# Retiming of the start-up phase: x preparation, routing, scatter, weight loading and slot clearing for the first sections

A Trainium2 kernel in raw Bass, reviewed for correctness before it was run.

## The reference

~~~python
import numpy as np
import jax
import jax.numpy as jnp
def _softmax(x, axis=-1):
    return jax.nn.softmax(x, axis=axis)
def _gelu(x):
    return jax.nn.gelu(x, approximate=True)
def _silu(x):
    return jax.nn.silu(x)
def _sigmoid(x):
    return jax.nn.sigmoid(x)
def _layernorm(x, axis=-1, eps=1e-05):
    m = jnp.mean(x, axis=axis, keepdims=True)
    v = jnp.var(x, axis=axis, keepdims=True)
    return (x - m) / jnp.sqrt(v + eps)
def _scatter_add(tgt, idx, src, axis=0):
    return tgt.at[idx].add(src)
def _segment_sum(src, seg, n):
    return jax.ops.segment_sum(src, seg, n)
kernel_name = 'mk_cond_resid_d2_seqx_r4_e851e7'
def setup_inputs(seed: int=0):
    np.random.seed(seed)
    _w = jnp.asarray
    def _rec_inputs():
        import jax
        import jax.numpy as jnp
        _rk = jax.random.key(seed)
        x = -0.0002928 + 1 * jax.random.normal(jax.random.fold_in(_rk, 1), (32, 256, 256), jnp.float32)
        _lenS = 256 - jax.random.randint(jax.random.fold_in(_rk, 7), (32,), 0, max(1, 256 // 4) + 1, jnp.int32)
        _lenS2 = 256 - jax.random.randint(jax.random.fold_in(_rk, 8), (32,), 0, max(1, 256 // 4) + 1, jnp.int32)
        cond_1024 = 0.0061147 + 1.02565 * jax.random.normal(jax.random.fold_in(_rk, 11), (32, 256), jnp.float32)
        return (x, cond_1024)
    x, cond_1024 = _rec_inputs()
    def _L0_cond_setup():
        import jax, jax.numpy as jnp
        import numpy as np
        D, HS, HE, E, K = (256, 512, 256, 8, 2)
        B, T = (4, 256)
        N_SHARED = 1
        key = jax.random.key(seed)
        ks = jax.random.split(key, 9)
        g = lambda k, shape, s: jax.random.normal(k, shape, jnp.float32) * s
        return {'x': g(ks[0], (B, T, D), 1.0), 't_emb': g(ks[1], (B, D), 1.0), 'router_W': g(ks[2], (2 * D, E), 0.01), 'router_bias': jnp.zeros((E,), jnp.float32), 'w1': g(ks[3], (D, HS), 0.02), 'w3': g(ks[4], (D, HS), 0.02), 'w2': g(ks[5], (HS, D), 0.02), 'W1e': g(ks[6], (E, D, HE), 0.02), 'W2e': g(ks[7], (E, HE, D), 0.02)}
    _L0_cond_all = _L0_cond_setup()
    _L0_cond_in = {k: v for k, v in _L0_cond_all.items() if k in ('router_W', 'router_bias', 'w1', 'w3', 'w2', 'W1e', 'W2e')}
    del _L0_cond_all
    def _L1_cond_setup():
        import jax, jax.numpy as jnp
        import numpy as np
        LATENT = 256
        key = jax.random.key(seed)
        k1, k2, k3, k4 = jax.random.split(key, 4)
        B, T, D = (64, 128, LATENT)
        h_t = jax.random.normal(k1, (B, D), dtype=jnp.float32)
        z = jax.random.normal(k2, (B, T, D), dtype=jnp.float32)
        bound = 1.0 / np.sqrt(2 * D)
        W = jax.random.uniform(k3, (D, 2 * D), minval=-bound, maxval=bound, dtype=jnp.float32)
        b = jax.random.uniform(k4, (D,), minval=-bound, maxval=bound, dtype=jnp.float32)
        alpha = jnp.full((D,), 0.1, dtype=jnp.float32)
        return {'h_t': h_t, 'z': z, 'W': W, 'b': b, 'alpha': alpha}
    _L1_cond_all = _L1_cond_setup()
    _L1_cond_in = {k: v for k, v in _L1_cond_all.items() if k in ('W', 'b', 'alpha')}
    del _L1_cond_all
    return {'x': x, 'cond_1024': cond_1024, 'L0_cond_router_W': _L0_cond_in['router_W'], 'L0_cond_router_bias': _L0_cond_in['router_bias'], 'L0_cond_w1': _L0_cond_in['w1'], 'L0_cond_w3': _L0_cond_in['w3'], 'L0_cond_w2': _L0_cond_in['w2'], 'L0_cond_W1e': _L0_cond_in['W1e'], 'L0_cond_W2e': _L0_cond_in['W2e'], 'L1_cond_W': _L1_cond_in['W'], 'L1_cond_b': _L1_cond_in['b'], 'L1_cond_alpha': _L1_cond_in['alpha']}
def reference(x, cond_1024, L0_cond_router_W, L0_cond_router_bias, L0_cond_w1, L0_cond_w3, L0_cond_w2, L0_cond_W1e, L0_cond_W2e, L1_cond_W, L1_cond_b, L1_cond_alpha):
    import jax
    import jax.numpy as jnp
    def _L0_cond_ref(x, t_emb, router_W, router_bias, w1, w3, w2, W1e, W2e):
        import jax, jax.numpy as jnp
        import numpy as np
        D, HS, HE, E, K = (256, 512, 256, 8, 2)
        B, T = (4, 256)
        N_SHARED = 1
        Bb, Tt, C = x.shape
        xf = x.reshape(-1, C)
        tf = jnp.broadcast_to(t_emb[:, None, :], (Bb, Tt, C)).reshape(-1, C)
        N = xf.shape[0]
        shared = jax.nn.silu(xf @ w1) * (xf @ w3) @ w2
        s = jax.nn.sigmoid((jnp.concatenate([xf, tf], axis=-1) @ router_W).astype(jnp.float32))
        sel_scores = s + router_bias
        _, topk_idx = jax.lax.top_k(sel_scores, K)
        s_sel = jnp.take_along_axis(s, topk_idx, axis=1)
        denom = s_sel.sum(axis=1, keepdims=True)
        gates = jnp.where(denom > 1e-09, s_sel / (denom + 1e-09), 1.0 / K).astype(x.dtype)
        combine = jnp.zeros((N, E), x.dtype).at[jnp.arange(N)[:, None], topk_idx].add(gates)
        h = jax.nn.gelu(jnp.einsum('nc,ech->enh', xf, W1e), approximate=False)
        y = jnp.einsum('enh,ehc->enc', h, W2e)
        routed = jnp.einsum('ne,enc->nc', combine, y)
        return ((shared + routed) / (N_SHARED + K)).reshape(Bb, Tt, C)
    def _L1_cond_ref(h_t, z, W, b, alpha):
        import jax, jax.numpy as jnp
        import numpy as np
        LATENT = 256
        D = h_t.shape[-1]
        Wh = W[:, :D]
        Wz = W[:, D:]
        leak = 1.0 - alpha
        def step(h, z_t):
            gate = jax.nn.sigmoid(h @ Wh.T + z_t @ Wz.T + b)
            h_new = jnp.tanh(h * leak + gate * z_t)
            return (h_new, h_new)
        _, hs = jax.lax.scan(step, h_t, jnp.swapaxes(z, 0, 1))
        return jnp.swapaxes(hs, 0, 1)
    x = x + _L0_cond_ref(x, cond_1024, L0_cond_router_W, L0_cond_router_bias, L0_cond_w1, L0_cond_w3, L0_cond_w2, L0_cond_W1e, L0_cond_W2e)
    x = x + _L1_cond_ref(cond_1024, x, L1_cond_W, L1_cond_b, L1_cond_alpha)
    return x
_drawn_inputs = setup_inputs
def setup_inputs(seed=0):
    import zlib
    import numpy as np
    out = dict(_drawn_inputs(seed))
    spreads = {'L0_cond_router_bias': (0.0, 0.548), 'L1_cond_alpha': (0.10000000149011612, 0.6)}
    factors = {'L0_cond_router_W': 7.679,
     'L0_cond_w1': 7.038,
     'L0_cond_w3': 6.938,
     'L0_cond_w2': 6.949,
     'L0_cond_W1e': 4.391,
     'L0_cond_W2e': 4.18,
     'L1_cond_b': 47.419}
    for name, (base, spread) in spreads.items():
        noise = np.random.default_rng([zlib.crc32(name.encode()), seed]).standard_normal(out[name].shape)
        drawn = base * np.exp(spread * noise) if base else spread * noise
        out[name] = jnp.asarray(drawn.astype(out[name].dtype))
    for name, factor in factors.items():
        out[name] = (out[name] * factor).astype(out[name].dtype)
    return out
~~~

## The kernel before

This version passed the check below.

Parts that the change does not touch are left out, as marked.

~~~python
from contextlib import ExitStack
from itertools import count
import concourse.bass as bass
from concourse import mybir
F32 = mybir.dt.float32
F16 = mybir.dt.float16
I32 = mybir.dt.int32
ALU = mybir.AluOpType
ACT = mybir.ActivationFunctionType
AX_X = mybir.AxisListType.X
P = 128
TOPK = 2
N_SHARED = 1
EXPERT, SHARED, DRAIN = "expert", "shared", "drain"
SECTIONS = (8,8,12,12,12,12)
GROUP = 4
N_DRAIN = 10
DOWN_LAG = 2
class Unit:
    def __init__(self, i, kind, n, k, nth):
        self.i, self.kind, self.n, self.k, self.nth = i, kind, n, k, nth
NS = len(SECTIONS)
PAIRS = [_j + 4 for _j in SECTIONS]
TILE0 = [sum(SECTIONS[:_n]) for _n in range(NS + 1)]
PAIR0 = [sum(PAIRS[:_n]) for _n in range(NS + 1)]
UNITS = []
START = []
FIRST_PAIR = []
FIRST_SHARED = []
for _n in range(NS):
    START.append(len(UNITS))
    for _kind in (EXPERT, SHARED) if _n > 0 else (SHARED, EXPERT):
        if _kind == EXPERT:
            FIRST_PAIR.append(len(UNITS))
            for _k in range(PAIRS[_n]):
                UNITS.append(Unit(len(UNITS), EXPERT, _n, _k, PAIR0[_n] + _k))
        else:
            FIRST_SHARED += range(len(UNITS), len(UNITS) + SECTIONS[_n], GROUP)
            for _k in range(SECTIONS[_n]):
                UNITS.append(Unit(len(UNITS), SHARED, _n, _k, TILE0[_n] + _k))
START.append(len(UNITS))
N_UNITS = len(UNITS)
UNITS += [Unit(N_UNITS + _k, DRAIN, NS, _k, _k) for _k in range(N_DRAIN)]
def section_of(tile):
    return max(n for n in range(NS) if TILE0[n] <= tile)
N_GROUPS = TILE0[NS] // GROUP
EARLY = SECTIONS[0] // GROUP
FINISH = [START[1] + 7 + 5 * _q if _q < EARLY else FIRST_SHARED[_q] + GROUP for _q in range(N_GROUPS)]
PREP_UNIT = {}
for _n in range(NS):
    for _q in range(TILE0[_n] // GROUP, TILE0[_n + 1] // GROUP):
        PREP_UNIT[_q] = -1 if _n < 2 else max(START[_n - 1] - 2 * (TILE0[_n + 1] // GROUP - _q), 0)
LOGITS_UNIT = [-3, 2] + [START[_n - 1] + 1 for _n in range(2, NS)]
NEXT_LEAD = 5
SCATTER_AT, GATHER_AT = [], []
for _n in range(NS):
    _first = LOGITS_UNIT[_n] + 7
    _end = START[_n] - 5
    SCATTER_AT.append([2 + max(_j // 2, _j - 3) if _n == 0 else _first + min(_j, _j * max(_end - _first, 1) // SECTIONS[_n]) for _j in range(SECTIONS[_n])])
    _first = FIRST_PAIR[_n] + PAIRS[_n]
    GATHER_AT.append([_first + _j + (2 if _n == 0 else 1) for _j in range(SECTIONS[_n])])
STEP, FILL = "step", "fill"
GATE, STATE = "gate", "state"
MIX, REST = "mix", "rest"
Z = "z"
OUT_AT = {
    41: 0, 45: 1, 51: 2, 57: 3, 62: 4, 66: 5, 71: 6, 75: 7, 78: 8, 82: 9, 86: 10, 90: 11, 94: 12, 99: 13, 103: 14,
    106: 15, 110: 16, 114: 17, 118: 18, 122: 19, 126: 20, 130: 21, 135: 22, 139: 23, 143: 24, 147: 25, 152: 26,
    156: 27, 157: 28, 158: 29, 159: 30, 160: 31,
}
PE_AT = {
# ... lines 72 to 139 left out
ACT_AT = {
# ... lines 141 to 258 left out
DVE_AT = {
# ... lines 260 to 364 left out
    (157, 5): ((REST, 236), (MIX, 237), (REST, 237), (MIX, 238), (REST, 238), (MIX, 239), (REST, 239), (MIX, 240),),
    (157, 6): ((REST, 240),), (157, 8): ((MIX, 241), (REST, 241), (MIX, 242),), (158, 4): ((REST, 242),),
    (158, 5): ((MIX, 243),), (158, 6): ((REST, 243),), (158, 7): ((MIX, 244),),
    (158, 8): ((REST, 244), (MIX, 245), (REST, 245), (MIX, 246),), (159, 1): ((REST, 246),),
    (159, 4): ((MIX, 247), (REST, 247), (MIX, 248), (REST, 248), (MIX, 249), (REST, 249), (MIX, 250), (REST, 250),),
    (159, 5): ((MIX, 251),), (159, 6): ((REST, 251),), (159, 9): ((MIX, 252),),
    (160, 3): ((REST, 252), (MIX, 253), (REST, 253), (MIX, 254), (REST, 254),), (160, 5): ((MIX, 255),),
    (160, 9): ((REST, 255),),
}
OUT, LOGITS, RANKS = "out", "logits", "ranks"
MISC = {_u + 1: (OUT, _c) for _u, _c in OUT_AT.items()}
for _n in range(NS):
    for _u, _what in ((0, LOGITS), (3 if _n == 0 else 4, RANKS)):
        _u += LOGITS_UNIT[_n]
        assert _u not in MISC, _u
        MISC[_u] = (_what, _n)
SPARE = [MISC[_u] for _u in sorted(MISC)]
TAKEN = 3.0e38
PAD = -3.0e38
FAR = 8192.0
N_ROUTER_CONST = 8
N_CONST = 18
N_ROUTE_LINKS = 11
MASK_LINK = 5
N_PLACE_LINKS = 11
SLOT_LINK = 10
OWNER_LINK = 9
def moe_gated_recurrence(nc, x, cond, router_w, router_b, w1, w3, w2, w1e, w2e, gate_w, gate_b, alpha, out):
    NB, T, C = x.shape
    E, _, HE = w1e.shape
    HS = w1.shape[1]
    KC = C // P
    TT = P // NB
    NJ = max(SECTIONS)
    TG = GROUP * TT
    G = TG * NB
    HALF = TG // 2
    COLS = KC * NB
    MID = HS // P
    NPAIR = max(PAIRS)
    NT = 2 * NPAIR
    NSTEP = T
    TS = 3 * HALF
    assert KC == 2 and HE == 2 * P and MID == 4 and E == 8 and TILE0[NS] * TT == T and GROUP == MID
    assert all(j % GROUP == 0 and (j * P * TOPK + E * (P - 1)) // P <= 2 * (j + 4) - 1 for j in SECTIONS)
    WUP = 64.0
    UP = 0.5 * WUP
    WDN = 64.0
    KEEP = 128.0
    HALVED = 0.5 / KEEP
    WSH = KEEP / (N_SHARED + TOPK)
    SHARE = 1.0 / ((N_SHARED + TOPK) * WDN)
    x_slots = [nc.dram_tensor(f"x_slots_{n}", [NT * P, 2 * C], F16).ap() for n in ("even", "odd")]
    y_slots = [nc.dram_tensor(f"y_slots_{n}", [NT * P, C], F32).ap() for n in ("even", "odd")]
    x_in = x.rearrange("b (q t j) c -> q b t (j c)", t=TT, j=GROUP)
    out_v = out.rearrange("b (a t j) c -> a b t (j c)", t=TT, j=2)
    with ExitStack() as ctx:
        def sb(name, shape, dt=F32):
            return ctx.enter_context(nc.sbuf_tensor(name, shape, dt))
        def sem(name):
            return ctx.enter_context(nc.semaphore(name))
        bank = [ctx.enter_context(nc.psum_tensor(f"bank{i}", [P, 512], F32)) for i in range(8)]
# ... lines 427 to 432 left out
        HL = ("high", "low")
# ... lines 434 to 453 left out
        NXT = 2
        x_tok = sb("x_tok", [P, NXT, GROUP, C])
        NXP = 4
        x_parts = sb("x_parts", [P, NXP, GROUP, 2, C], F16)
        NXS = max(a + b for a, b in zip(SECTIONS, SECTIONS[1:])) // GROUP
# ... lines 459 to 498 left out
        NIN = 4
        xe = sb("xe", [P, NIN, 2, KC, 2 * P], F16)
        full32 = sb("full32", [P, 2, 512])
        NR = 4
        hid = [sb(f"hid_{h}", [P, NR, 512], F16) for h in HL]
        NYS = 3
        y_pair = sb("y_pair", [P, NYS, 2 * C])
        NYG = 2 * GROUP
# ... lines 507 to 511 left out
        NZQ = 5
# ... lines 513 to 515 left out
        NZS = 4
# ... lines 517 to 523 left out
        NSTAGE = 4
        gb_hi, gb_lo, gb_lo2 = (zs[0][0:2, i].rearrange("p t k b -> p (t k b)")[:, 0:C] for i in range(3))
        NW = 4 * C
# ... lines 527 to 597 left out
        def released(eng, what, part):
# ... lines 599 to 606 left out
            else:
                eng.wait_ge(s_rk, part + 1)
        def turned(eng, q):
            eng.wait_ge(s_xs[q % NXP], (q // NXP + 1) * (16 * GROUP))
        def scattered(eng, n):
            eng.wait_ge(s_scat[n % 2], sum(SECTIONS[n % 2:n + 1:2]) * (16 * TOPK))
        def up_bank(u):
            return up_ps[u.k % 2]
        def shared_bank(u, i):
            return turn3[(2 * u.k + i) % 3]
        def down_bank(u):
            return down_ps if u.k % 2 == 0 else y_ps[1]
        def after_shared(eng, n, at):
            use = max(v for v in range(2 * SECTIONS[n]) if v % 3 == at)
            eng.wait_ge((s_su, s_prod)[use % 2], TILE0[n] + use // 2 + 1)
        def up_free(eng, u):
            if u.k >= 2 or u.n == 1:
                eng.wait_ge(s_hi, u.i - 1)
            else:
                after_shared(eng, max(u.n - 1, 0), u.k)
        def shared_free(eng, u, i):
            use = 2 * u.k + i
# ... lines 629 to 632 left out
            elif use == 2:
                eng.wait_ge(s_ev, PAIR0[u.n + 1] - 1)
            else:
                eng.wait_ge((s_su, s_prod)[(use - 3) % 2], TILE0[u.n] + (use - 3) // 2 + 1)
        def down_free(eng, u):
            if u.k >= 2 or u.n == 1:
                eng.wait_ge(s_ev, u.nth - 1)
            elif u.k == 0:
                after_shared(eng, max(u.n - 1, 0), 2)
            elif u.n == 0:
                eng.wait_ge(s_part, EARLY * KC)
            else:
                eng.wait_ge(s_z, TILE0[u.n] // GROUP * KC)
        CONV = [("w13", 0), ("w13", 1), ("w2", 0)]
        N_SHARED_CONV = len(CONV)
        N_ACT_LOADS = 2
        CONV += [("w1e", i) for i in range(4)] + [("w2e", i) for i in range(4)]
        CONV_SLOT = [-1] * NSTAGE + [0, 1, 2, 3, 4, 5, 6]
        CONSTANTS_AT, SETUP_AT = FIRST_PAIR[0] + 2, FIRST_PAIR[0] + 3
        def conv_parts(key):
            kind, i = key
            if kind == "w1e":
                k, m = divmod(i, 2)
                src = w1e[:, k * P:(k + 1) * P, m * P:(m + 1) * P].rearrange("e p h -> p e h")
                return src, [w[k][m][:].rearrange("p e h -> p (e h)") for w in w1e_s], 1, E, P
            if kind == "w2e":
                k, part = divmod(i, 2)
                some = slice(part * (E // 2), (part + 1) * (E // 2))
                src = w2e[some, k * P:(k + 1) * P, :].rearrange("e p c -> p e c")
                return src, [w[k][:, some].rearrange("p e c -> p (e c)") for w in w2e_s], 1, E // 2, C
            if kind == "w13":
                src, dst = (w1, w3)[i].rearrange("(k p) h -> p k h", p=P), [w[:, i] for w in w13_s]
                return src, [d.rearrange("p k h -> p (k h)") for d in dst], 1, KC, HS
            src, dst = w2.rearrange("(k p) h -> p k h", p=P), [w[:, :, :] for w in w2_s]
            return src, [d.rearrange("p k h -> p (k h)") for d in dst], 1, MID, C
        def conv_scale(n):
            return WSH if CONV[n][0] == "w2" else WUP
        def bcast(ap, J):
            return ap[:, 0:J].rearrange("p (j a) -> p j a", a=1).broadcast_to([P, J, E])
# ... lines 672 to 685 left out
            return zq[:, c // 2 % NZQ, (c % 2) * HALF:(c % 2 + 1) * HALF]
        block = ctx.enter_context(nc.Block())
        @block.sync
        def _(sp):
            def load_x(q):
                if q >= NXT:
                    sp.wait_ge(s_xlo, 2 * (q - NXT) + 2)
                sp.dma_start(x_tok[:, q % NXT].rearrange("p j c -> p (j c)"), x_in[q]).then_inc(s_x[q % NXT], 16)
            def load_res(q):
                if q > 0:
                    sp.wait_ge(s_r, q * GROUP)
                sp.dma_start(x_res[:].rearrange("p j c -> p (j c)"), x_in[q]).then_inc(s_res, 16)
            def turn_x(q):
                if q >= NXS:
                    sp.wait_ge(s_up, FIRST_SHARED[q - NXS] + MID)
                for i in range(2):
                    sp.wait_ge(s_xlo, 2 * q + i + 1)
                    for j in (2 * i, 2 * i + 1):
                        sp.dma_start_transpose(xs[:, q % NXS].rearrange("p h k s -> p (h k) s")[:, :, j * P:(j + 1) * P],
                                               x_parts[:, q % NXP, j].rearrange("p h c -> p (h c)")).then_inc(s_xs[q % NXP], 16)
            def load_weight(n):
                src, _, a, k, w = conv_parts(CONV[n])
                if n >= NSTAGE:
                    sp.wait_ge(s_conv, n - NSTAGE + 1)
                dst = stage[:, n % NSTAGE, 0:a * k * w]
                if a == 1:
                    sp.dma_start(dst.rearrange("p (k w) -> p k w", k=k), src).then_inc(s_stage[n % NSTAGE], 16)
                else:
                    sp.dma_start(dst.rearrange("p (a k w) -> p a k w", a=a, k=k), src
                                 ).then_inc(s_stage[n % NSTAGE], 16)
            def load_pair(n, p):
                nth = PAIR0[n] + p
                if nth >= NIN:
                    sp.wait_ge(s_up, unit_of(n, p - NIN) + 1 if p >= NIN else unit_of(n - 1, PAIRS[n - 1] + p - NIN) + 1)
                rows = P if p == PAIRS[n] - 1 else 2 * P
                sp.dma_start_transpose(xe[:, nth % NIN].rearrange("p h k s -> p (h k) s")[:, :, 0:rows],
                                       x_slots[n % 2][2 * p * P:2 * p * P + rows, :]).then_inc(s_xin[nth % NIN], 16)
            def first_pairs(n):
                scattered(sp, n)
                for p in range(NIN):
                    load_pair(n, p)
            def store(c):
                sp.wait_ge(s_otok, c + 1)
                sp.dma_start(out_v[c], o_tok[:, c % 2].rearrange("p j c -> p (j c)")).then_inc(s_out[c % 4], 16)
            def store_pair(u):
                sp.wait_ge(s_ev, u.nth + 1)
                n_rows = tiles_of(u) * P
                sp.dma_start(y_slots[u.n % 2][2 * u.k * P:2 * u.k * P + n_rows, :].rearrange("(i p) c -> p i c", p=P),
                             y_pair[:, u.nth % NYS, 0:tiles_of(u) * C].rearrange("p (i c) -> p i c", c=C)
                             ).then_inc(s_yw[u.nth % NYS], 16)
            def prepare(at):
                for q in range(N_GROUPS):
                    if PREP_UNIT[q] == at:
                        turn_x(q)
                        if q + NXT < N_GROUPS:
                            load_x(q + NXT)
            def body(u):
                for q in range(N_GROUPS):
                    if u.i == FINISH[q] - 2:
                        load_res(q)
                if u.kind == EXPERT and u.k + NIN < PAIRS[u.n]:
                    load_pair(u.n, u.k + NIN)
                elif u.kind == EXPERT and u.n == 0:
                    if u.k + NIN == PAIRS[0]:
                        scattered(sp, 1)
                    load_pair(1, u.k + NIN - PAIRS[0])
                prepare(u.i)
                done = units_at(u.i - DOWN_LAG, EXPERT)
                if done and (u.kind == EXPERT or u.k == 0):
                    store_pair(done)
                    if u.kind == SHARED:
                        store_pair(units_at(u.i - 1, EXPERT))
                if MISC.get(u.i, (None,))[0] == OUT:
                    store(MISC[u.i][1])
                for n in range(2, NS):
                    if u.i + NEXT_LEAD == FIRST_PAIR[n]:
                        first_pairs(n)
            for q in range(NXT):
                load_x(q)
            for q in range(TILE0[1] // GROUP):
                turn_x(q)
            load_weight(N_ACT_LOADS)
            for q in range(TILE0[1] // GROUP):
                load_x(q + NXT)
            for n in range(N_ACT_LOADS + 1, NSTAGE + 2):
                load_weight(n)
            for q in range(TILE0[1] // GROUP, N_GROUPS):
                if PREP_UNIT[q] < 0:
                    turn_x(q)
                    if q + NXT < N_GROUPS:
                        load_x(q + NXT)
            for n in range(NSTAGE + 2, len(CONV)):
                load_weight(n)
            for k in range(KC):
                sp.dma_start(al[:, k:k + 1], alpha.rearrange("(k p a) -> k p a", p=P, a=1)[k]).then_inc(s_small, 16)
            sp.dma_start(gb_in[:], gate_b.rearrange("(a c) -> a c", a=1).broadcast_to([2, C])).then_inc(s_small, 16)
            sp.dma_start(gw, gate_w.rearrange("(k p) c -> p k c", p=P)).then_inc(s_gw, 16)
            first_pairs(0)
            for u in UNITS:
                body(u)
            for part in range(4):
                sp.wait_ge(s_out[part], 16 * (NSTEP // HALF // 4))
        @block.gpsimd
        def _(pool):
# ... lines 790 to 793 left out
            nc.gpsimd.memset(ident_keep[:], 0.0).then_inc(s_ident, 1)
            pool.wait_ge(s_ident, 3)
            nc.gpsimd.affine_select(out=ident[:], in_=ident[:], compare_op=ALU.not_equal, fill=1.0,
                                    base=0, pattern=[[-1, P]], channel_multiplier=1).then_inc(s_ident, 1)
            nc.gpsimd.affine_select(out=below[:], in_=below[:], compare_op=ALU.is_gt, fill=0.0,
                                    base=0, pattern=[[1, P]], channel_multiplier=-1).then_inc(s_ident, 1)
            nc.gpsimd.affine_select(out=ident_keep[:], in_=ident_keep[:], compare_op=ALU.not_equal, fill=KEEP,
                                    base=0, pattern=[[-1, P]], channel_multiplier=1).then_inc(s_ident, 1)
            pool.iota(full_at[:], pattern=[[P, NJ]], base=0, channel_multiplier=0,
                      allow_small_or_imprecise_dtypes=True).then_inc(s_ident, 1)
            pool.iota(tile_no[:], pattern=[[1, NT]], base=0, channel_multiplier=0,
                      allow_small_or_imprecise_dtypes=True).then_inc(s_ident, 1)
            cleared = {}
            def clear_slots(at, par, first, last):
                cleared[at] = first < last
                if first < last:
                    pool.dma_start(x_slots[par][2 * first * P:2 * last * P, :].rearrange("(a p i) c -> p a (i c)", p=P, i=2),
                                   zeros[:].rearrange("p (a c) -> p a c", a=1).broadcast_to([P, last - first, 4 * C])
                                   ).then_inc(s_zero[at], 16)
            for q in range(TILE0[1] // GROUP):
                turned(pool, q)
            pool.wait_ge(s_zero0, 2)
            clear_slots(0, 0, 0, PAIRS[0])
            clear_slots(1, 1, 0, PAIRS[1])
            passed = [0]
            def pass_fence():
                passed[0] += 1
                if passed[0] > 1:
                    pool.wait_ge(s_fence, passed[0] - 1)
                nc.gpsimd.tensor_tensor(fence_pool[:], zero2[:, 0:1], zero2[:, 1:2], ALU.mult).then_inc(s_fence, 1)
            def at_slots(n, j, k):
                return bass.IndirectOffsetOnAxis(ap=where[:, n % 3, j, k:k + 1], axis=0)
            def scatter(n, j):
                if j == 0:
                    pool.wait_ge(s_xlo, TILE0[n + 1] // 2)
                    pool.wait_ge(s_chain, n * N_PLACE_LINKS + SLOT_LINK)
                    if n < 4 and cleared[n]:
                        pool.wait_ge(s_zero[n], 16)
                    pass_fence()
                q, i = divmod(TILE0[n] + j, GROUP)
                for k in range(TOPK):
                    pool.indirect_dma_start(x_slots[n % 2], at_slots(n, j, k),
                                            x_parts[:, q % NXP, i].rearrange("p h c -> p (h c)"), None).then_inc(s_scat[n % 2], 16)
            def gather(n, j):
                if j == 0:
                    if n == 0:
                        pool.wait_ge(s_conv, len(CONV))
                    for i in range(NYS):
                        pool.wait_ge(s_yw[i], 16 * len(range(i, PAIR0[n + 1], NYS)))
                    pass_fence()
                tile = TILE0[n] + j
                if tile >= NYG:
                    pool.wait_ge(s_r, tile - NYG + 1)
                for k in range(TOPK):
                    pool.indirect_dma_start(y_got[:, tile % NYG, k, :], None, y_slots[n % 2][0:(2 * PAIRS[n] - 1) * P, :],
                                            at_slots(n, j, k)).then_inc(s_got[tile % NYG], 16)
            def body(u):
                paced = False
                for n in range(NS):
                    for at, transfer in ((SCATTER_AT, scatter), (GATHER_AT, gather)):
                        for j in range(SECTIONS[n]):
                            if at[n][j] == u.i:
                                if not paced and u.i > 0:
                                    pool.wait_ge(s_up, min(u.i, N_UNITS))
                                    paced = True
                                transfer(n, j)
# ... lines 860 to 865 left out
        def _(act):
            act.dma_start(cond_in[:], cond).then_inc(s_cond, 16)
            act.dma_start(rw[:], router_w.rearrange("(k p) e -> p k e", p=P)).then_inc(s_rw, 16)
            nc.scalar.preload_act_table(ACT.Sigmoid)
            act.dma_start(rbias[:], router_b.rearrange("(a e) -> a e", a=1).broadcast_to([P, E])
                          ).then_inc(s_rbias, 16)
            def x_high(q, i):
                if i == 0:
                    act.wait_ge(s_x[q % NXT], (q // NXT + 1) * 16)
                    if q >= NXP:
                        scattered(act, section_of((q - NXP) * GROUP))
# ... lines 877 to 879 left out
            def act_sigmoid(n):
                J = SECTIONS[n]
                act.wait_ge(s_lg, n + 1)
                if n > 0:
                    act.wait_ge(s_comb, n)
                nc.scalar.activation(sg[:, 0:J], lg[:, 0:J], ACT.Sigmoid).then_inc(s_sg, 1)
                nc.scalar.preload_act_table(ACT.Gelu if n > 0 else ACT.Silu)
            def act_out(c):
                act.wait_ge(s_turno, c + 1)
                if c >= 2:
                    act.wait_ge(s_out[(c - 2) % 4], ((c - 2) // 4 + 1) * 16)
                nc.scalar.activation(o_tok[:, c % 2].rearrange("p j c -> p (j c)"),
                                     spare[:], ACT.Copy).then_inc(s_otok, 1)
            def gelu_full(u):
                act.wait_ge(s_up, u.i + 1)
                nc.scalar.activation(full32[:, u.i % 2, 0:hidden(u)], up_bank(u)[:, 0:hidden(u)], ACT.Gelu, scale=1.0 / UP)
            def gelu_high(u):
                nc.scalar.activation(hid[0][:, u.i % NR, 0:hidden(u)], up_bank(u)[:, 0:hidden(u)], ACT.Gelu, scale=1.0 / UP
                                     ).then_inc(s_hi, 1)
            def result(u):
                act.wait_ge(s_down, u.i + 1)
                if u.nth >= NYS:
                    act.wait_ge(s_yw[u.nth % NYS], u.nth // NYS * 16)
                some = slice(0, tiles_of(u) * C)
                nc.scalar.activation(y_pair[:, u.nth % NYS, some], down_bank(u)[:, some], ACT.Copy).then_inc(s_ev, 1)
            def silu(u):
                act.wait_ge(s_up, u.i + 1)
                if u.i >= 2:
                    act.wait_ge(s_lo, u.i - 1)
                nc.scalar.activation(full32[:, u.i % 2], shared_bank(u, 0)[:], ACT.Silu, scale=1.0 / UP).then_inc(s_su, 1)
            def shared_high(u):
                act.wait_ge(s_prod, u.nth + 1)
                nc.scalar.activation(hid[0][:, u.i % NR], full32[:, u.i % 2], ACT.Copy).then_inc(s_hi, 1)
            def act_residual(q, gap):
                if q == EARLY:
                    act.wait_ge(s_z, EARLY * KC)
                if q >= NZQ:
                    act.wait_ge(s_och, 2 * (q - NZQ) + 2)
                if q >= EARLY:
                    act.wait_ge(s_y, q + 1)
                else:
                    act.wait_ge(s_down, FIRST_SHARED[q] + MID)
                for kc in range(KC):
                    if kc > 0:
                        gap()
                    nc.scalar.activation(by_step(zq[:, q % NZQ, :, kc, :]), by_token(y_ps[kc]),
                                         ACT.Copy, scale=HALVED).then_inc(s_part if q < EARLY else s_z, 1)
            def act_z(c):
                act.wait_ge(s_z, (c // 2 + 1) * KC)
                if c >= NZS:
                    act.wait_ge(s_step, (c - NZS) * HALF + 1)
                nc.scalar.activation(flat(zs[0][:, c % NZS]), flat(z_of(c)), ACT.Copy).then_inc(s_zhi, 1)
            def act_gate(s):
                act.wait_ge(s_step, s + 1)
                nc.scalar.activation(flat3(th[:, s % 2]), gate_sums(s), ACT.Tanh, scale=0.5 / UP
                                     ).then_inc(s_th, 1)
            def act_h(s):
                act.wait_ge(s_pre, s + 1)
                if s >= TS and s % HALF == 0:
                    act.wait_ge(s_och, (s - TS) // HALF + 1)
                src = flat3(pre[:, s % 2])
                nc.scalar.activation(flat3(hs[0][:, s % 2]), src, ACT.Tanh).then_inc(s_hhi, 1)
                nc.scalar.activation(flat3(hist[:, s % TS]), src, ACT.Tanh).then_inc(s_h, 1)
            def prepare(at, i):
                for q in range(N_GROUPS):
                    if PREP_UNIT[q] == at:
                        x_high(q, i)
            def body(u):
# ... lines 948 to 987 left out
                gap()
                for n in range(1, NS):
                    if u.i == LOGITS_UNIT[n] + 1:
                        act_sigmoid(n)
                gap()
                for n in range(len(CONV)):
                    if CONV_SLOT[n] == u.i:
                        conv(n)
                if u.i == SETUP_AT:
                    recurrence_setup()
                gap()
            def conv(n):
                _, dst, a, k, w = conv_parts(CONV[n])
                act.wait_ge(s_stage[n % NSTAGE], 16 * (n // NSTAGE + 1))
                nc.scalar.activation(dst[0], stage[:, n % NSTAGE, 0:a * k * w], ACT.Copy, scale=conv_scale(n)
                                     ).then_inc(s_convhi, 1)
            def recurrence_setup():
                for i in range(2):
                    act.wait_ge(s_turn0, i + 1)
                    nc.scalar.activation(flat3(gwt[0][:, KC * i:KC * i + KC]), gate_ps[i][:], ACT.Copy,
                                         scale=(UP, WUP)[i]).then_inc(s_gwhi, 1)
                nc.scalar.activation(hs[0][:, 1], cond_t[:, :, :, 0], ACT.Copy).then_inc(s_hhi, 1)
                nc.scalar.activation(hist[:, TS - 1], cond_t[:, :, :, 0], ACT.Copy).then_inc(s_h, 1)
            for q in range(TILE0[1] // GROUP):
                for i in range(2):
                    x_high(q, i)
                if q < N_ACT_LOADS:
                    src, _, a, k, w = conv_parts(CONV[q])
                    act.dma_start(stage[:, q].rearrange("p (k w) -> p k w", k=k), src).then_inc(s_stage[q], 16)
            for n in range(N_ACT_LOADS):
                conv(n)
            act.wait_ge(s_condt, 1)
            act_sigmoid(0)
            for n in range(N_ACT_LOADS, NSTAGE):
                conv(n)
            for q in range(TILE0[1] // GROUP, N_GROUPS):
                for i in range(2):
                    if PREP_UNIT[q] < 0:
                        x_high(q, i)
            for u in UNITS:
                body(u)
        @block.vector
        def _(dve):
            done = [0]
            def link(ins):
                done[0] += 1
                ins.then_inc(s_const, 1)
                dve.wait_ge(s_const, done[0])
            def low_x(q, i):
                dve.wait_ge(s_xhi, 2 * q + i + 1)
                dve.scalar_tensor_tensor(x_parts[:, q % NXP, 2 * i:2 * i + 2, 1, :], x_tok[:, q % NXT, 2 * i:2 * i + 2, :], 0.5,
                                         x_parts[:, q % NXP, 2 * i:2 * i + 2, 0, :], ALU.mult, ALU.subtract
                                         ).then_inc(s_xlo, 1)
            def logits(n):
                J = SECTIONS[n]
# ... lines 1043 to 1047 left out
            def chain(s, g, steps, first, last, gap):
                for n in range(first, last + 1):
                    if n > first:
                        gap()
                    if n > 0:
                        dve.wait_ge(s, g * (len(steps) - 1) + n)
                    for i in steps[n]:
                        ins = i()
                    if n < len(steps) - 1:
                        ins.then_inc(s, 1)
                return ins
# ... lines 1059 to 1125 left out
            N_PLACE = N_PLACE_LINKS + 1
            def place(n, first, last, gap):
                J = SECTIONS[n]
# ... lines 1129 to 1146 left out
            def gated(q, i, gap):
# ... lines 1148 to 1154 left out
                if i == 0:
                    dve.wait_ge(s_res, (q + 1) * 16)
                dve.wait_ge(s_got[at], (tile // NYG + 1) * (16 * TOPK))
                dve.scalar_tensor_tensor(r_part[:, i % 2], y_got[:, at, 0], gate2[:, n % 3, j, 0:1], x_res[:, i],
                                         ALU.mult, ALU.add).then_inc(s_rp, 1)
# ... lines 1160 to 1192 left out
            def out_channels(c, gap):
# ... lines 1194 to 1204 left out
                ins.then_inc(s_och, 1)
            def prepare(at, i):
                for q in range(N_GROUPS):
                    if PREP_UNIT[q] == at:
                        low_x(q, i)
            def body(u):
                at = count()
                def gap():
                    for what, s in DVE_AT.get((u.i, next(at)), ()):
                        if what == MIX:
                            rec_pre(s)
                        elif what == REST:
                            rec_low(s)
                        else:
                            low_z(s)
                before = units_at(u.i - 1, SHARED)
# ... lines 1221 to 1227 left out
                gap()
                for q in range(N_GROUPS):
                    for v in range(2):
                        if u.i == FINISH[q] + v:
# ... lines 1232 to 1244 left out
                    gap()
                if u.i in OUT_AT:
                    out_channels(OUT_AT[u.i], gap)
                gap()
                for n in range(NS):
                    since = u.i - LOGITS_UNIT[n]
                    if since == 0:
                        logits(n)
                    if n > 0 and since == 1:
                        route(n, 0, 5, gap)
                    if n > 0 and since == 2:
                        route(n, 6, N_ROUTE_LINKS, gap)
                    if n > 0 and since == 4:
                        place(n, 0, 5, gap)
                    if n > 0 and since == 5:
                        place(n, 6, N_PLACE - 1, gap)
                gap()
                for n in range(len(CONV)):
                    if CONV_SLOT[n] == u.i:
                        conv(n)
                if u.i == CONSTANTS_AT:
                    constants()
                if u.i == SETUP_AT:
                    recurrence_setup()
                gap()
            def conv(n):
                _, dst, a, k, w = conv_parts(CONV[n])
                dve.wait_ge(s_convhi, n + 1)
                dve.scalar_tensor_tensor(dst[1], stage[:, n % NSTAGE, 0:a * k * w], conv_scale(n), dst[0],
                                         ALU.mult, ALU.subtract).then_inc(s_conv, 1)
            def constants():
                dve.wait_ge(s_small, 16 * 3)
# ... lines 1277 to 1306 left out
            link(dve.scalar_tensor_tensor(rwx[1][:], rw[:, 0:KC, :], WUP, rwx[0][:], ALU.mult, ALU.subtract))
            assert done[0] == N_ROUTER_CONST
            for q in range(TILE0[1] // GROUP):
                for i in range(2):
                    low_x(q, i)
            dve.wait_ge(s_clg_ps, 2)
            link(dve.tensor_copy(cond_lg[:], bank[1][:, 0:E]))
            for n in range(N_ACT_LOADS):
                conv(n)
            logits(0)
            dve.wait_ge(s_rbias, 16)
            route(0, 0, N_ROUTE_LINKS, lambda: None)
            for n in range(N_ACT_LOADS, NSTAGE):
                conv(n)
            dve.wait_ge(s_ident, 8)
            place(0, 0, N_PLACE - 1, lambda: None)
            for q in range(TILE0[1] // GROUP, N_GROUPS):
                for i in range(2):
                    if PREP_UNIT[q] < 0:
                        low_x(q, i)
            for u in UNITS:
                body(u)
        @block.tensor
        def _(pe):
            def mm(out_ap, w, mov, start, stop):
                return pe.matmul(out_ap, w, mov, start=start, stop=stop, skip_group_check=True)
            def pairs(out_ap, w, mov, start, stop, chunks):
                last, n = None, len(chunks) * 3
                for i, k in enumerate(chunks):
                    for j, (a, c) in enumerate(((0, 0), (1, 0), (0, 1))):
# ... lines 1337 to 1339 left out
            MOST = 12
# ... lines 1341 to 1358 left out
            def expert_unit(up, down, gap):
                if up:
                    if up.nth == 0:
                        pe.wait_ge(s_conv, len(CONV))
                    if not down:
                        up_free(pe, up)
# ... lines 1365 to 1387 left out
            def up_shared(u, gap):
                q, m = divmod(u.nth, MID)
                if u.nth == 0:
                    pe.wait_ge(s_conv, N_ACT_LOADS)
                for i in range(2):
                    shared_free(pe, u, i)
# ... lines 1394 to 1403 left out
            def down_shared(u):
# ... lines 1405 to 1411 left out
                if u.nth == 0:
                    pe.wait_ge(s_conv, N_SHARED_CONV)
                pe.wait_ge(s_lo, u.i + 1)
                for kc in range(KC):
# ... lines 1416 to 1454 left out
            def misc(what, part):
# ... lines 1456 to 1465 left out
                elif what == RANKS:
                    J = SECTIONS[part]
# ... lines 1468 to 1543 left out
_INS = ['x', 'cond_1024', 'L0_cond_router_W', 'L0_cond_router_bias', 'L0_cond_w1', 'L0_cond_w3', 'L0_cond_w2',
        'L0_cond_W1e', 'L0_cond_W2e', 'L1_cond_W', 'L1_cond_b', 'L1_cond_alpha']
_OUTS = [((32, 256, 256), 'float32')]
def kernel(**inputs):
# ... lines 1548 to 1553 left out
    for name in _INS:
        a = _np.ascontiguousarray(inputs[name])
        arrays[f"in_{name}_dram"] = a
        args.append(nc.dram_tensor(f"in_{name}_dram", a.shape, _mybir.dt.from_np(a.dtype), kind="ExternalInput").ap())
    for i, (shape, dtype) in enumerate(_OUTS):
        dt = _mybir.dt.from_np(_np.dtype(dtype))
        args.append(nc.dram_tensor(f"out_{i}_dram", shape, dt, kind="ExternalOutput").ap())
# ... lines 1561 to 1565 left out
~~~

## The change

The change evens out the work before and during the first two sections. Group 3's preparation moves into unit 0, groups 4 and 5 are prepared earlier, and the transposes of groups 4 to 6 are issued one tile per unit. Routing for sections 1 and 2 moves to later units, for section 1 with a shorter step to ranking, and the scatters move to match. The third shared weight is loaded from the ACT queue, the expert weights are converted in units 1 to 6, and the clearing of the x slots no longer waits for the first transposes.

~~~diff
--- before.py
+++ after.py
@@ -49,15 +49,17 @@
 PREP_UNIT = {}
 for _n in range(NS):
     for _q in range(TILE0[_n] // GROUP, TILE0[_n + 1] // GROUP):
         PREP_UNIT[_q] = -1 if _n < 2 else max(START[_n - 1] - 2 * (TILE0[_n + 1] // GROUP - _q), 0)
-LOGITS_UNIT = [-3, 2] + [START[_n - 1] + 1 for _n in range(2, NS)]
+PREP_UNIT.update({3: 0, 4: 8, 5: 12, 6: 18})
+LOGITS_UNIT = [-3, 4, 23] + [START[_n - 1] + 1 for _n in range(3, NS)]
+RANKS_AFTER = [3, 3] + [4] * (NS - 2)
 NEXT_LEAD = 5
 SCATTER_AT, GATHER_AT = [], []
 for _n in range(NS):
-    _first = LOGITS_UNIT[_n] + 7
+    _first = LOGITS_UNIT[_n] + RANKS_AFTER[_n] + (2 if _n == 1 else 3)
     _end = START[_n] - 5
-    SCATTER_AT.append([2 + max(_j // 2, _j - 3) if _n == 0 else _first + min(_j, _j * max(_end - _first, 1) // SECTIONS[_n]) for _j in range(SECTIONS[_n])])
+    SCATTER_AT.append([2 + _j // 2 if _n == 0 else 9 + _j if _n == 1 else _first + min(_j, _j * max(_end - _first, 1) // SECTIONS[_n]) for _j in range(SECTIONS[_n])])
     _first = FIRST_PAIR[_n] + PAIRS[_n]
     GATHER_AT.append([_first + _j + (2 if _n == 0 else 1) for _j in range(SECTIONS[_n])])
 STEP, FILL = "step", "fill"
 GATE, STATE = "gate", "state"
@@ -373,9 +375,9 @@
 }
 OUT, LOGITS, RANKS = "out", "logits", "ranks"
 MISC = {_u + 1: (OUT, _c) for _u, _c in OUT_AT.items()}
 for _n in range(NS):
-    for _u, _what in ((0, LOGITS), (3 if _n == 0 else 4, RANKS)):
+    for _u, _what in ((0, LOGITS), (RANKS_AFTER[_n], RANKS)):
         _u += LOGITS_UNIT[_n]
         assert _u not in MISC, _u
         MISC[_u] = (_what, _n)
 SPARE = [MISC[_u] for _u in sorted(MISC)]
@@ -646,9 +648,9 @@
         CONV = [("w13", 0), ("w13", 1), ("w2", 0)]
         N_SHARED_CONV = len(CONV)
         N_ACT_LOADS = 2
         CONV += [("w1e", i) for i in range(4)] + [("w2e", i) for i in range(4)]
-        CONV_SLOT = [-1] * NSTAGE + [0, 1, 2, 3, 4, 5, 6]
+        CONV_SLOT = [-1] * N_SHARED_CONV + [1, 1, 2, 2, 3, 4, 5, 6]
         CONSTANTS_AT, SETUP_AT = FIRST_PAIR[0] + 2, FIRST_PAIR[0] + 3
         def conv_parts(key):
             kind, i = key
             if kind == "w1e":
@@ -694,16 +696,17 @@
             def load_res(q):
                 if q > 0:
                     sp.wait_ge(s_r, q * GROUP)
                 sp.dma_start(x_res[:].rearrange("p j c -> p (j c)"), x_in[q]).then_inc(s_res, 16)
-            def turn_x(q):
+            def turn_tile(q, j):
                 if q >= NXS:
                     sp.wait_ge(s_up, FIRST_SHARED[q - NXS] + MID)
-                for i in range(2):
-                    sp.wait_ge(s_xlo, 2 * q + i + 1)
-                    for j in (2 * i, 2 * i + 1):
-                        sp.dma_start_transpose(xs[:, q % NXS].rearrange("p h k s -> p (h k) s")[:, :, j * P:(j + 1) * P],
-                                               x_parts[:, q % NXP, j].rearrange("p h c -> p (h c)")).then_inc(s_xs[q % NXP], 16)
+                sp.wait_ge(s_xlo, 2 * q + j // 2 + 1)
+                sp.dma_start_transpose(xs[:, q % NXS].rearrange("p h k s -> p (h k) s")[:, :, j * P:(j + 1) * P],
+                                       x_parts[:, q % NXP, j].rearrange("p h c -> p (h c)")).then_inc(s_xs[q % NXP], 16)
+            def turn_x(q):
+                for j in range(GROUP):
+                    turn_tile(q, j)
             def load_weight(n):
                 src, _, a, k, w = conv_parts(CONV[n])
                 if n >= NSTAGE:
                     sp.wait_ge(s_conv, n - NSTAGE + 1)
@@ -733,13 +736,15 @@
                 sp.dma_start(y_slots[u.n % 2][2 * u.k * P:2 * u.k * P + n_rows, :].rearrange("(i p) c -> p i c", p=P),
                              y_pair[:, u.nth % NYS, 0:tiles_of(u) * C].rearrange("p (i c) -> p i c", c=C)
                              ).then_inc(s_yw[u.nth % NYS], 16)
             def prepare(at):
-                for q in range(N_GROUPS):
-                    if PREP_UNIT[q] == at:
-                        turn_x(q)
-                        if q + NXT < N_GROUPS:
-                            load_x(q + NXT)
+                for q in range(TILE0[2] // GROUP, N_GROUPS):
+                    spread = section_of(q * GROUP) == 2
+                    for j in range(GROUP):
+                        if PREP_UNIT[q] + (j if spread else 0) == at:
+                            turn_tile(q, j)
+                            if j == GROUP - 1 and q + NXT < N_GROUPS:
+                                load_x(q + NXT)
             def body(u):
                 for q in range(N_GROUPS):
                     if u.i == FINISH[q] - 2:
                         load_res(q)
@@ -763,19 +768,17 @@
             for q in range(NXT):
                 load_x(q)
             for q in range(TILE0[1] // GROUP):
                 turn_x(q)
-            load_weight(N_ACT_LOADS)
             for q in range(TILE0[1] // GROUP):
                 load_x(q + NXT)
-            for n in range(N_ACT_LOADS + 1, NSTAGE + 2):
+            for n in range(N_SHARED_CONV, NSTAGE + 3):
                 load_weight(n)
-            for q in range(TILE0[1] // GROUP, N_GROUPS):
-                if PREP_UNIT[q] < 0:
-                    turn_x(q)
-                    if q + NXT < N_GROUPS:
-                        load_x(q + NXT)
-            for n in range(NSTAGE + 2, len(CONV)):
+            for q in range(TILE0[1] // GROUP, TILE0[2] // GROUP):
+                turn_x(q)
+                load_weight(NSTAGE + 1 + q)
+                load_x(q + NXT)
+            for n in range(NSTAGE + 5, len(CONV)):
                 load_weight(n)
             for k in range(KC):
                 sp.dma_start(al[:, k:k + 1], alpha.rearrange("(k p a) -> k p a", p=P, a=1)[k]).then_inc(s_small, 16)
             sp.dma_start(gb_in[:], gate_b.rearrange("(a c) -> a c", a=1).broadcast_to([2, C])).then_inc(s_small, 16)
@@ -809,12 +812,12 @@
                 if first < last:
                     pool.dma_start(x_slots[par][2 * first * P:2 * last * P, :].rearrange("(a p i) c -> p a (i c)", p=P, i=2),
                                    zeros[:].rearrange("p (a c) -> p a c", a=1).broadcast_to([P, last - first, 4 * C])
                                    ).then_inc(s_zero[at], 16)
-            for q in range(TILE0[1] // GROUP):
-                turned(pool, q)
+            pool.wait_ge(s_x[1], 16)
             pool.wait_ge(s_zero0, 2)
             clear_slots(0, 0, 0, PAIRS[0])
+            pool.wait_ge(s_conv, N_SHARED_CONV + 4)
             clear_slots(1, 1, 0, PAIRS[1])
             passed = [0]
             def pass_fence():
                 passed[0] += 1
@@ -1010,16 +1013,16 @@
                 nc.scalar.activation(hist[:, TS - 1], cond_t[:, :, :, 0], ACT.Copy).then_inc(s_h, 1)
             for q in range(TILE0[1] // GROUP):
                 for i in range(2):
                     x_high(q, i)
-                if q < N_ACT_LOADS:
-                    src, _, a, k, w = conv_parts(CONV[q])
-                    act.dma_start(stage[:, q].rearrange("p (k w) -> p k w", k=k), src).then_inc(s_stage[q], 16)
+                for n in (q, N_ACT_LOADS) if q == N_ACT_LOADS - 1 else (q,):
+                    src, _, a, k, w = conv_parts(CONV[n])
+                    act.dma_start(stage[:, n].rearrange("p (k w) -> p k w", k=k), src).then_inc(s_stage[n], 16)
             for n in range(N_ACT_LOADS):
                 conv(n)
             act.wait_ge(s_condt, 1)
             act_sigmoid(0)
-            for n in range(N_ACT_LOADS, NSTAGE):
+            for n in range(N_ACT_LOADS, N_SHARED_CONV):
                 conv(n)
             for q in range(TILE0[1] // GROUP, N_GROUPS):
                 for i in range(2):
                     if PREP_UNIT[q] < 0:
@@ -1253,11 +1256,11 @@
                     if n > 0 and since == 1:
                         route(n, 0, 5, gap)
                     if n > 0 and since == 2:
                         route(n, 6, N_ROUTE_LINKS, gap)
-                    if n > 0 and since == 4:
+                    if n > 0 and since == RANKS_AFTER[n]:
                         place(n, 0, 5, gap)
-                    if n > 0 and since == 5:
+                    if n > 0 and since == RANKS_AFTER[n] + 1:
                         place(n, 6, N_PLACE - 1, gap)
                 gap()
                 for n in range(len(CONV)):
                     if CONV_SLOT[n] == u.i:
@@ -1315,9 +1318,9 @@
                 conv(n)
             logits(0)
             dve.wait_ge(s_rbias, 16)
             route(0, 0, N_ROUTE_LINKS, lambda: None)
-            for n in range(N_ACT_LOADS, NSTAGE):
+            for n in range(N_ACT_LOADS, N_SHARED_CONV):
                 conv(n)
             dve.wait_ge(s_ident, 8)
             place(0, 0, N_PLACE - 1, lambda: None)
             for q in range(TILE0[1] // GROUP, N_GROUPS):
~~~

## The check

The check is the build for the chip, then a run in the instruction-level simulator with its race detector on. The run must end, and the outputs must be finite and agree with the reference within bounds. The ways it can end:

A. it passes
B. a data race: two accesses to the same memory (SBUF, PSUM or DRAM) that nothing orders, a PSUM bank conflict among them
C. a semaphore race: a wait that different increments can meet, or an increment or clear that is not ordered with a wait and can change what the wait sees
D. deadlock or hang: instructions wait on each other for ever, whether the build finds the cycle, the simulator stops, or the run times out
E. NaN or inf turns up in an output or on the way
F. wrong values: finite, but they differ from the reference by more than the check allows
G. a read of memory that was never written or still holds another tile's data, or an access out of bounds
H. the build refuses the kernel: no space, an operand or instruction that the hardware rules do not allow, or a check of the builder such as low-precision accumulation
I. the chip stops the program with an error

## The review, before the run

Derived numbers:
- Units: section 0 shared 0–7 and expert 8–19, section 1 expert 20–31 and shared 32–39, section 2 from 40.
- `LOGITS_UNIT` is -3, 4, 23, 41, 69, 97. Ranks fall at 0, 7, 27, 45, 73, 101.
- OUT entries start at 42 and miss all of these, so `assert _u not in MISC` holds. The order of `SPARE` is unchanged.

**Weight staging.** ACT loads 0, 1, 2. SP loads 3–6, then 7 and 8 through `load_weight(NSTAGE + 1 + q)`, then 9 and 10, so each weight is loaded once. Every kind is 1024 elements, which fits `stage[:, n]`. Slot 2 is filled by ACT (16) and then by load 6 after `s_conv >= 3`; `conv(6)` waits for 32. Load 7 needs conv 3 (unit 1), load 8 conv 4 (unit 1), loads 9 and 10 convs 5 and 6 (unit 2). Their converts run in units 3, 4, 5, 6, so no wait points forward. The first expert unit still waits for all 11.

**SP prologue order.** `turn_x(3)` now sits behind load 7 and needs `s_xlo >= 8` from DVE unit 0. PE first needs group 3 for logits in unit 4. `load_x(4)` and `load_x(5)` need `s_xlo` 6 and 8. There is no cycle.

**Group preparation.** Group 3 is below `NXP`, so its x_high in unit 0 waits for no scatter. Group 4 (ACT unit 8) waits for section 0's scatter, issued at units 2–5. Group 6 (unit 18) waits for section 1's scatter, issued at 9–16. SP's `prepare` starts at group 4, so group 3 is not turned twice. Tiles go at 8–11, 12–15 and 18–21, four per group, so the 64 in `turned` still holds. Logits for section 2 at PE unit 23 need SP unit 21, which needs `s_up >= 22`. Group 6 reuses `xs` slot 0 after `s_up >= 4`.

**Pool.** Dropping `turned(pool, q)` removes pacing; `scatter` still waits for `s_xlo`, the chain and `s_zero`. `pool.wait_ge(s_x[1], 16)` can be met only by `load_x(1)`, because `load_x(3)` starts after ACT has seen that 16. The wait for `s_conv` 7 ends in DVE unit 2, which needs no scatter. The zero fill for section 1 is ordered by `s_zero[1]`.

**Scatter against pair loads.** SP waits for section 1's scatter in unit 16. Pool's last scatter needs `s_up >= 16`, which SP's own `load_pair(0, 11)` had already required. Section 2 scatters at 30–34, and SP needs them at 35. The scatter overwrites section 0's rows only after `s_up >= 30`, so the old transposes have finished. Gather of section 1 still interleaves at 33, as before.

**Routing.** For section 1, route runs at DVE 5–6 and place at 7–8. The PE ranks at 7 need the mask finished by DVE 6.

**Least trusted place: units 27 and 28.** Section 2's ranks and place now share these units with `FINISH[0]`. DVE does `gated` before place in its body, and place waits for PE's ranks in unit 27. A cycle would need PE to finish all four residual tiles before ranks in unit 27, but DVE splits them over `FINISH[q] + v`. For later groups the last down projection falls at `FINISH + 1`, so the PE side almost surely follows the split. That PE code is left out.

**Gap tables.** `DVE_AT` is keyed by gap count and the tables are unchanged. Units 22, 23 and 26 lose gaps, but no recurrence work can exist before group 0 finishes at 27. Units 27 and 28 gain gaps after the FINISH part, so no entry is skipped.

**Safe:** `x_tok` reuse follows `s_xlo`; `where` and `gate2` use `n % 3`; all DMA transposes stay on SP; arithmetic is untouched.

Chances: A 81%, B 5%, C 3%, D 7%, E 0.5%, F 1.5%, G 1%, H 0.7%, I 0.3%.

Forecast: A

## The result

The version passed the check. It also gave the right result on a Trainium2 chip.

## Which parts matter

Each of these was run through the same check:

- the change without its part at lines 698 to 741 (from `def turn_x(q):`) of the kernel before: failed with a data race ("RaceCondition: Single-core race (core 0) / WRITE(xs) without proper synchronization with prior op READ(xs) which is PE instruction #167, but this WRITE is only synchronized with PE instructions through #140. The current op is SDMA packets on HWDGE queue of SP (qSPDynamicHW) engines 0,1,2,3,4,5,6,7,8,9,10,11,12,13,14,15 (#38 on engine 0). / Prior Instruction I-7804 :  PE Matmult out=[dt.float32@bank7_set+32:[[512, 128], [1, 8]]] in=[dt.float16@rwx_low_set:[[16, 128], [1, 8]], dt.float16@xs_set+6144:[[12288, 128], [1, 128]]] start_tensor_calc=False stop_te")
- the change without its part at lines 767 to 817 (from `load_weight(N_ACT_LOADS)`) of the kernel before: failed with a data race ("RaceCondition: Single-core race (core 0) / WRITE(y_got) without proper synchronization with prior op WRITE(y_got) that updates s_stage2 to 16, but this WRITE only waited on s_stage2 >= 0. Both are SDMA packets (numbered per (queue, engine) ring, over the whole run, in the order their producers registered them): prior is packets on HWDGE queue of Activation (qActDynamicHW) engines 0,1,2,3,4,5,6,7,8,9,10,11,12,13,14,15 (#5 on engine 0); current is packets on HWDGE queue of SP (qSPDynamicHW) engines 0,1,2,3,4,5,6,7,8,9,10,11,12,13,14,15 (#10 on engine 0): d")
- the change without its part at lines 1014 to 1021 (from `if q < N_ACT_LOADS:`) of the kernel before: deadlocked ("DeadlockException: Deadlock detected! / simulate(): machine quiescent with 53 timeline(s) still parked — deadlock: /   core 0 I-1757: parked on SemWait { wait: SyncWait { sync_type: semaphore, id: 114, ant_name: Some("s_stage2"), wait_mode: sem_ge_imm, wait_value: Some(16), wait_reg: None }, receive_overhead_ns: 8 }")

## Why

As far as the printed code shows, the change holds because each moved load and transpose is still issued once, with its consumer's wait unchanged, and the waits that moved close no cycle. The three runs with a part left out show what two of the moves rest on.

**Group 3 is turned once.** The change sets `PREP_UNIT.update({3: 0, 4: 8, 5: 12, 6: 18})`, while SP's prologue still turns groups 2 and 3 through `range(TILE0[1] // GROUP, TILE0[2] // GROUP)`. SP's `prepare` therefore has to skip group 3, and `for q in range(TILE0[2] // GROUP, N_GROUPS)` starts it at 4.

With the old `prepare`, `PREP_UNIT[3] == 0` makes SP turn group 3 again, and load group 5 again, in unit 0. That run failed with a race on `xs`, and its numbers fit this reading:
- One `xs` slot is 2048 elements (2 halves, `KC` = 2, 512 columns) and `NXS` is 6, which gives the row of 12288. `xs_set+6144` is then slot 3.
- `bank7_set+32`, at 8 columns per tile, is tile 4 of a section. In section 1 that is tile 12, the first tile of group 3.

So PE was reading group 3 for section 1's logits. The first turn alone brings `s_xs[3]` to 64, and the second turn waits only on `s_xlo`, which is already met. Nothing orders it after PE's read.

**Each weight is staged once.** ACT now issues weights 0, 1 and 2, and SP starts at `range(N_SHARED_CONV, NSTAGE + 3)`.
- With SP's old list kept, ACT and SP both load weight 2. (That run also took back Pool's new waits, and the old list's test `PREP_UNIT[q] < 0` leaves group 3 unturned; the message is about the double load.) The tool reports two writes of `y_got` tied to `s_stage2`, so `stage` appears to share that buffer. On SP, two `load_x` and eight transposes come before `load_weight(N_ACT_LOADS)`, which matches "#10" if counting starts at zero. On ACT, five DMAs come before weight 2, which matches "#5".
- With ACT's old loop kept, nobody loads weight 2. The waiter is ACT's `conv(2)` in its prologue, on `s_stage[2]` at 16. The only other early increment of that semaphore is SP's `load_weight(6)`, which first waits for `s_conv >= 3`. That count needs conv 2, so the two wait on each other, and the tool shows the wait on `s_stage2` for 16.

**The staging ring never waits on later work.** Loads 7, 8, 9 and 10 need `s_conv` 4, 5, 6 and 7. `CONV_SLOT = [-1] * N_SHARED_CONV + [1, 1, 2, 2, 3, 4, 5, 6]` supplies these in units 1, 1, 2 and 2, and converts weights 7 to 10 in units 3 to 6. Placing conv 3 behind work that needs group 3's transposes would close a cycle, because `turn_x(3)` sits after `load_weight(7)` on SP (not run).

**Pool's new waits.** `pool.wait_ge(s_x[1], 16)` can be met only by `load_x(1)`. `load_x(3)` waits for `s_xlo >= 4`, which comes after ACT has seen that 16. The wait for `s_conv` 7 ends in DVE unit 2, which needs no scatter.

**Ranks and place.** `MISC` and the DVE body both take the offset from `RANKS_AFTER[n]`, so PE and DVE move together. Had DVE kept 4 and 5 for section 1, its place would start at unit 8 while PE ranks at 7 (not run).

**Not settled.** No run isolates `CONV_SLOT`, `RANKS_AFTER`, the scatter units or the Pool waits. PE's misc and residual code is mostly left out, so its order in units 27 and 28 rests on the pass.

## On a chip

The version also gave the right result on a Trainium2 chip, so for that run the output is settled. The Trainium skill's page "DMA: Bandwidth & Descriptors" says that two transposing streams in flight together can silently corrupt both outputs; in the printed code every `dma_start_transpose` is issued from SP, and the change keeps it so. How much the chip's timing could vary over many runs is not shown.

## The review in hindsight

The forecast was right. Two of its counting steps are the ones that the later runs tested: "SP's `prepare` starts at group 4, so group 3 is not turned twice" and "ACT loads 0, 1, 2 ... so each weight is loaded once". The runs with a part left out broke these two facts, though each also took back other lines of the change. A second turn of group 3 raced with the logits read, a second load of weight 2 raced with the first, and a missing load of weight 2 deadlocked.

The check of loads 7 to 10 against the units in `CONV_SLOT` was also sound. It ruled out one possible deadlock, since SP now holds `turn_x(3)` behind `load_weight(7)`.

The least trusted place, units 27 and 28, did not fail. The review rested there on PE lines that are left out and said so.

## What to carry to other kernels

When a piece of work moves from one engine's list to another, list every issuer and count the issues per buffer. In the runs here, one issue too many was a data race and one too few was a deadlock. When an entry of a schedule table changes, check every loop that reads the table, including a loop that used to skip the item because of its old value. In a staging ring, write beside each load the trip of the conversion that frees its slot, and make sure that this trip does not need work queued behind the load.
